# Transformer block: attention, routed experts, low-rank feed-forward, then two causal attentions

A Trainium2 kernel in Tile, and a series of changes to it. Each change is traced through the code, then its result is given.

Activations for eight batches stay in SBUF in `acc`. TensorE forms projections, scores and weighted sums in eight PSUM banks, which `share_banks` divides into rings; VectorE takes maxima, ScalarE takes exponentials and GpSimd does sums and masks. During the first attention a side stream computes expert affinities, scatters tokens into the DRAM buffer `hs_d`, and runs 23 expert blocks of 256 rows. The causal layer holds negated queries: a bank holds -s, the row maximum is added through a spare query row against a key row of ones, and `Exp` uses a scale of -0.25. Tile dependencies order readers after writers and govern the reuse of slots, while Python code order sets the order in which tiles of one tag are first written.

## The inputs

The reference program's inputs, by name, type and shape:

~~~text
L0_attn_x: float32 [8, 512, 256]
L0_attn_W_qkv: float32 [256, 768]
L0_attn_b_qkv: float32 [768]
L0_ffn_centroids: float32 [8, 256]
L0_ffn_ln_g: float32 [8, 256]
L0_ffn_ln_b: float32 [8, 256]
L0_ffn_w1: float32 [8, 1024, 256]
L0_ffn_b1: float32 [8, 1024]
L0_ffn_w2: float32 [8, 256, 1024]
L0_ffn_b2: float32 [8, 256]
L1_attn_Wqkv_w: float32 [768, 256]
L1_attn_Wqkv_b: float32 [768]
L1_attn_conv_w: float32 [256, 256, 3]
L1_attn_conv_b: float32 [256]
L1_attn_out_w: float32 [256, 256]
L1_attn_out_b: float32 [256]
L1_ffn_U1: float32 [256, 64]
L1_ffn_V1: float32 [64, 1024]
L1_ffn_b1: float32 [1024]
L1_ffn_U2: float32 [1024, 64]
L1_ffn_V2: float32 [64, 256]
L1_ffn_b2: float32 [256]
~~~

## The kernel

This version passes the check below. Parts that the changes do not touch are left out, as marked.

~~~python
from contextlib import ExitStack
import concourse.bass as bass
import concourse.tile as tile
from concourse import mybir
from concourse.bass import IndirectOffsetOnAxis
from concourse.masks import make_identity, make_upper_triangular
from concourse._compat import with_exitstack
F32 = mybir.dt.float32
BF16 = mybir.dt.bfloat16
I32 = mybir.dt.int32
AF = mybir.ActivationFunctionType
ALU = mybir.AluOpType
AX = mybir.AxisListType
ET = mybir.EngineType
PSUM = bass.MemoryType.PSUM
DRAM = bass.MemoryType.DRAM
P = 128
NB = 8
S = 512
D = 256
NC = S // P
NT = NB * NC
HG = 4
HD = 16
PH = 32
NE = 8
FF = 1024
NFC = FF // P
EPS = 1e-5
NEG = -1e30
TB = 256
NBLK = NB * S // TB + NE - 1
RANK = 64
STEPS = (8, 6)
LEAD = (12, 12)
EARLY = 4
MOE_PER_STEP = 2.08
LAG = 7
O_W1 = 0
O_W2 = O_W1 + 2 * FF
O_G = O_W2 + NFC * D
O_B = O_G + 2
O_B1 = O_B + 2
O_B2 = O_B1 + NFC
ROW = O_B2 + D
FIRST = (
    "s3 c1 n1 a0", "n2 f1 s4 s5", "n3 f2 a1 s6 s7 c2", "f3 a2 n4", "f4 a3 n5", "f5 a4 n6", "f6 a5 n7",
    "f7 a6 a7",
)
SECOND = (
    "g0 g1", "", "", "+0", "P0 g2", "+1", "P1 g3", "", "+2", "P2 g4", "+3", "P3 g5", "s0", "S0 s1", "S1 s2", "S2 s3",
    "S3", "c", "n0", "N0 n1", "f0 N1", "n2 f1", "N2", "n3 f2", "N3", "f3",
)
THIRD = (
    "+4", "P4 s4 g6", "S4 +5", "P5 s5 g7", "S5 +6", "P6 s6", "S6 +7", "P7 s7", "S7", "c", "n4", "N4 f4", "", "n5",
    "N5 f5", "", "n6", "N6 f6", "", "n7", "N7 f7",
)
SC_SEQ = (
# ... lines 59 to 62 left out
MX_SEQ = (
# ... lines 64 to 66 left out
AV_AT = (
# ... lines 68 to 70 left out
    def __init__(self, t):
        self.t = t
class Work:
    def __init__(self):
        self.due = []
        self.n = 0
        self.stream = iter(())
        self.gate = 0
        self.room = 0.0
    def add(self, earliest, deadline, cost, fn):
        self.due.append((deadline, self.n, earliest, cost, fn))
        self.n += 1
        self.due.sort(key=lambda d: d[:2])
    def first(self):
        while self.due and self.due[0][0] < 0:
            self.due.pop(0)[4]()
    def fill(self, t, per_step, most):
        self.room = min(self.room + per_step, 2 * per_step)
        n = 0
# ... lines 90 to 111 left out
    def drain(self):
        while self.due:
            self.due.pop(0)[4]()
        for _ in self.stream:
            pass
@with_exitstack
def block_kernel(ctx: ExitStack, tc: tile.TileContext, x, a0_wqk, a0_bqk, a0_wv, a0_bv, cent, experts,
# ... lines 119 to 123 left out
    const = ctx.enter_context(tc.tile_pool(name="const", bufs=1))
    big = ctx.enter_context(tc.tile_pool(name="big", bufs=NB))
    work = ctx.enter_context(tc.tile_pool(name="work", bufs=2))
    small = ctx.enter_context(tc.tile_pool(name="small", bufs=4))
    psum = ctx.enter_context(tc.tile_pool(name="psum", bufs=1, space=PSUM))
    dram = ctx.enter_context(tc.tile_pool(name="dram", bufs=1, space=DRAM))
    acc = []
    for b in range(NB):
        a = big.tile([P, NC, D], F32, tag="acc", name=f"acc{b}")
        nc.sync.dma_start(out=a, in_=xr[b])
        acc.append(a)
    ident = const.tile([P, P], F32, name="ident")
    make_identity(nc, ident)
    vbuf = []
    def value_buffer(pool):
        v = pool.tile([P, NC, 16, PH], F32, name=f"v{len(vbuf)}", bufs=1)
        nc.gpsimd.memset(v, 0.0)
        nc.gpsimd.memset(v[:, :, :, HD : HD + 1], 1.0)
        vbuf.append(v)
    for _ in range(2):
        value_buffer(const)
    banks = [psum.tile([P, S], F32, name=f"bank{i}") for i in range(8)]
    rings = {}
    def share_banks(**kinds):
        rings.update({k: list(v) for k, v in kinds.items()})
    def bank(kind="mm"):
        rings[kind].append(rings[kind].pop(0))
        return rings[kind][-1]
    def banks_first():
        share_banks(mx=banks[:4], mm=banks[4:])
    def banks_alone():
        share_banks(mx=banks[:3], sc=banks[3:6], av=banks[6:7], mm=banks[7:])
    def banks_last():
        share_banks(sc=banks[:5], av=banks[6:7], mm=banks[5:6] + banks[7:])
    def banks_experts():
        share_banks(mx=banks[:2], sc=banks[4:6], av=banks[6:7], mm=banks[2:4] + banks[7:])
    class Norms:
        def __init__(self, pool, bs, nm, twice):
            self.bs, self.nm, self.twice = bs, nm, twice
            n = len(bs) * NC
            self.mv = pool.tile([P, n, 2], F32, name=f"mv{nm}", bufs=1)
            self.rs = pool.tile([P, 2 if twice else 1, n], F32, name=f"rs{nm}", bufs=1)
            self.rs1 = pool.tile([P, n], F32, name=f"rs1{nm}", bufs=1) if twice else None
            self.nm2 = pool.tile([P, n], F32, name=f"nn{nm}", bufs=1) if twice else None
            self.nm_t = pool.tile([P, n], F32, name=f"nm{nm}", bufs=1)
        def stats(self, i, chunks=range(NC)):
            src = acc[self.bs[i]]
            st = small.tile([P, NC, 6], F32, tag="st", name=f"st{self.nm}_{i}_{chunks[0]}")
            for c in chunks:
                nc.vector.bn_stats(st[:, c, :], src[:, c, :])
                nc.vector.bn_aggr(self.mv[:, i * NC + c, :], st[:, c, :])
        def close(self):
            rs = self.rs
            nc.vector.tensor_scalar(rs[:, 0, :], self.mv[:, :, 1], EPS, None, ALU.add)
            if self.twice:
                nc.vector.tensor_scalar(rs[:, 1, :], self.mv[:, :, 1], 1.0 + EPS, EPS * EPS, ALU.mult, ALU.add)
            nc.scalar.activation(rs, rs, AF.Sqrt)
            nc.vector.reciprocal(rs, rs)
            if self.twice:
                nc.vector.scalar_tensor_tensor(self.nm2, self.mv[:, :, 0], -1.0, rs[:, 1, :], ALU.mult, ALU.mult)
                nc.vector.tensor_scalar(self.rs1, rs[:, 0, :], 1.0, None, ALU.add)
            nc.vector.scalar_tensor_tensor(self.nm_t, self.mv[:, :, 0], -1.0, rs[:, 0, :], ALU.mult, ALU.mult)
        def norm(self, i, dst, chunks=range(NC)):
            for c in chunks:
                n = i * NC + c
                nc.scalar.activation(
                    dst[:, c, :], acc[self.bs[i]][:, c, :], AF.Identity, bias=self.nm_t[:, n : n + 1],
                    scale=self.rs[:, 0, n : n + 1],
                )
    def to_features(src, dst, off, k, nm, eng=None):
        ps = bank()
        for c in range(NC):
            nc.tensor.transpose(ps[:, c * P : (c + 1) * P], src[:, c, k * P : (k + 1) * P], ident)
        if k == 0 and eng is None:
            nc.vector.tensor_copy(dst[:, k, off : off + S], ps)
        else:
            nc.scalar.copy(dst[:, k, off : off + S], ps)
    row_i = const.tile([P, 2], I32, name="row_i")
    nc.gpsimd.iota(row_i[:, 0:1], pattern=[[0, 1]], base=0, channel_multiplier=1)
    nc.vector.tensor_scalar(row_i[:, 1:2], row_i[:, 0:1], HD, None, ALU.bitwise_and)
    rows = const.tile([P, 2], F32, name="rows")
    nc.vector.tensor_scalar(rows[:, 0:1], row_i[:, 1:2], 0, None, ALU.is_equal)
    nc.vector.tensor_scalar(rows[:, 1:2], row_i[:, 1:2], 0, None, ALU.is_gt)
    less_rows = const.tile([P, 2], F32, name="less_rows")
    nc.vector.tensor_scalar(less_rows, rows, -1.0, None, ALU.mult)
    def take(ps, half, bias, dst, eng, rows=rows):
        if eng == "v":
            nc.vector.tensor_scalar(dst, ps, rows[:, half : half + 1], bias[:, half : half + 1], ALU.mult, ALU.add)
        else:
            nc.scalar.activation(
                dst, ps, AF.Identity, bias=bias[:, half : half + 1], scale=rows[:, half : half + 1]
            )
    def project(w, col, src, nm):
        ps = bank()
        for k in range(2):
            nc.tensor.matmul(
                ps, lhsT=w[:, k, col : col + P], rhs=src[:, k, :], start=(k == 0), stop=(k == 1)
            )
        return ps
    def values(w, bias, src, dst, h, nm):
        ps = bank()
        for j in range(2):
# ... lines 226 to 241 left out
    class Job:
        def __init__(self, nm, causal, scale, v, g, done, pool):
            self.nm, self.causal, self.scale, self.v, self.g, self.done = nm, causal, scale, v, g, done
            self.pool = pool
            self.q = self.k = None
            self.m = None
            self.seq = int(causal)
            self.shift_row = (HD, 0)[g % 2]
            self.e = {}
            self.av = None
        def scores(self, i):
            blocks, pr = MX_SEQ[self.causal][i]
            if i == 0:
                self.m = small.tile([P, NC, 4, 1], F32, tag="m", name=f"m{self.nm}")
# ... lines 256 to 261 left out
            mm = [
                [
                    lambda h=h, qc=qc, at=at, nk=nk: nc.tensor.matmul(
# ... lines 265 to 267 left out
                        start=True,
                        stop=True,
                    )
                    for h in (2 * pr, 2 * pr + 1)
                ]
                for qc, at, nk in reversed(parts)
            ]
            def after():
                for h in (2 * pr, 2 * pr + 1):
                    for qc, at, nk in parts:
                        src = heads[h % 2][:, at : at + nk]
                        if not self.causal:
                            nc.vector.tensor_reduce(self.m[:, qc, h, :], src, AX.X, ALU.max, negate=True)
                            continue
                        junk = l1.tile([P, S], BF16, tag="junk", name=f"jk{self.nm}_{qc}_{h}", bufs=1)
                        nc.vector.tensor_tensor_reduce(
                            out=junk[:, :nk], in0=src, in1=cmask[:, S - nk :], scale=-1.0, scalar=-3e38,
                            op0=ALU.add, op1=ALU.max, accum_out=self.m[:, qc, h, :],
                        )
            return mm, after
        def shift(self):
            ps = bank()
            nc.tensor.transpose(ps[0 : 4 * NC, 0:P], self.m.rearrange("p c h o -> p (c h o)"), ident)
            mT = small.tile([4 * NC, P], F32, tag="mT", name=f"mT{self.nm}")
            nc.vector.tensor_copy(mT, ps[0 : 4 * NC, 0:P])
            for c in range(NC):
                nc.sync.dma_start(out=self.q[self.shift_row : P : PH, c * P : (c + 1) * P], in_=mT[4 * c : 4 * c + 4, :])
        def exps(self, i):
            blocks, pr = SC_SEQ[self.seq][i]
            heads = [bank("sc") for _ in range(2)]
            parts, at = [], 0
            for kc in blocks:
                lo = kc * P if self.causal else 0
                parts.append((kc, at, lo))
                at += S - lo
            mm = [
                [
                    lambda h=h, kc=kc, at=at, lo=lo: nc.tensor.matmul(
                        heads[h % 2][:, at : at + S - lo],
                        lhsT=self.k[h * PH : (h + 1) * PH, kc * P : (kc + 1) * P],
                        rhs=self.q[h * PH : (h + 1) * PH, lo:],
                        start=True,
                        stop=True,
                    )
                    for h in (2 * pr, 2 * pr + 1)
                ]
                for kc, at, lo in reversed(parts)
            ]
            n = at
            def after():
                e = self.pool.tile(
                    [P, 2, n], F32, tag=f"e{blocks[0]}" if self.causal else "e", name=f"e{self.nm}_{i}",
                    bufs=3 if self.causal else 4,
                )
                for h in range(2):
                    if self.causal:
                        first = heads[h][:, : len(blocks) * P]
                        nc.scalar.activation(first, first, AF.Relu)
                    nc.scalar.activation(e[:, h, :], heads[h][:, :n], AF.Exp, scale=self.scale)
                if self.causal:
                    diag = e[:, :, : len(blocks) * P].rearrange("p h (b q) -> p h b q", q=P)
                    nc.gpsimd.affine_select(
                        out=diag, in_=diag, pattern=[[0, 2], [0, len(blocks)], [1, P]], compare_op=ALU.is_ge,
                        fill=0.0, base=0, channel_multiplier=-1,
                    )
                for kc, at, lo in parts:
                    self.e[kc, pr] = e[:, :, at : at + S - lo]
            return mm, after
        def attend(self, kc, first, last):
            if first:
                self.av = bank("av")
            lo = kc * P if self.causal else 0
            es = [self.e.pop((kc, pr)) for pr in range(2)]
            for h in range(4):
                nc.tensor.matmul(
                    self.av[h * PH : (h + 1) * PH, lo:],
                    lhsT=self.v[:, kc, 4 * self.g + h, :],
                    rhs=es[h // 2][:, h % 2, :],
                    start=first,
                    stop=last,
                )
# ... lines 349 to 359 left out
        def attend(t):
            for job, blocks, last in attends.pop(t, ()):
                for kc in blocks:
                    job.attend(kc, kc == 0, last and kc == blocks[-1])
                if last:
                    job.done(job, t)
# ... lines 366 to 394 left out
    def second(pieces):
        for p in pieces.split():
# ... lines 397 to 406 left out
            if do == "g":
                fgs[b] = mid.tile([P, NC, D], F32, tag="fg", name=f"fg{b}", bufs=2)
# ... lines 409 to 416 left out
            elif do in "+P":
                for c in range(2) if do == "+" else range(2, NC):
# ... lines 419 to 422 left out
                    )
            elif do in "sS":
                n.stats(n.bs.index(b), range(2) if do == "s" else range(2, NC))
            elif do in "nN":
                if do == "n":
                    yns[b] = work.tile([P, NC, D], F32, tag="o", name=f"yn{b}")
                n.norm(n.bs.index(b), yns[b], range(2) if do == "n" else range(2, NC))
            else:
                t = big.tile([P, 2, S], F32, tag="xT", name=f"yT{b}")
                for k in range(2):
                    to_features(yns[b], t, 0, k, f"c{b}")
                xT1.append(t)
    xT = []
    pos_i = const.tile([P, NT], I32, name="pos_i")
    alpha = const.tile([P, NT], F32, name="alpha")
    wrow_i = const.tile([P, NBLK], I32, name="wrow_i")
    hs_d = dram.tile([NBLK * TB, D], F32, name="hs_d")
    fs_d = dram.tile([NBLK * TB, D], F32, name="fs_d")
    xT1 = []
    mids = ExitStack()
    mid = mids.enter_context(tc.tile_pool(name="mid", bufs=1, side="right"))
    u1_sb = mid.tile([P, 2, 2, RANK], F32, name="u1_sb")
    v1_sb = mid.tile([P, FF], F32, name="v1_sb")
    v2_sb = mid.tile([P, D], F32, name="v2_sb")
    fb1_sb = mid.tile([P, NFC], F32, name="fb1_sb")
    u2_sb = mid.tile([P, NFC, RANK], F32, name="u2_sb")
    ob_sb = const.tile([P, D], F32, name="ob_sb")
    def load_ffn():
        for i in range(2):
            r = slice(i * RANK, (i + 1) * RANK)
            nc.sync.dma_start(out=u1_sb[:, :, i, :], in_=u1)
            nc.sync.dma_start(out=v1_sb[r, :], in_=v1)
            nc.sync.dma_start(out=v2_sb[r, :], in_=v2)
        nc.sync.dma_start(out=fb1_sb, in_=f_b1)
        nc.sync.dma_start(out=u2_sb, in_=u2)
    with ExitStack() as l0:
        w0 = l0.enter_context(tc.tile_pool(name="w0", bufs=1))
        q0 = l0.enter_context(tc.tile_pool(name="q0", bufs=4))
        wqk0 = w0.tile([P, 2, 2 * D], F32, name="wqk0")
        nc.scalar.dma_start(out=wqk0, in_=a0_wqk)
        bqk0 = w0.tile([P, 4, 2], F32, name="bqk0")
        nc.scalar.dma_start(out=bqk0, in_=a0_bqk)
        wv0 = w0.tile([P, 2, D], F32, name="wv0")
        nc.scalar.dma_start(out=wv0, in_=a0_wv)
        bv0 = w0.tile([P, D], F32, name="bv0")
        nc.scalar.dma_start(out=bv0, in_=a0_bv)
        cent_sb = w0.tile([P, 2, PH], F32, name="cent_sb")
# ... lines 470 to 472 left out
        pre = later.enter_context(tc.tile_pool(name="pre", bufs=1))
        aff = pre.tile([P, NT, NE], F32, name="aff")
        zeros = pre.tile([P, 2 * D], F32, name="zeros")
        nc.gpsimd.memset(zeros, 0.0)
        hs_z = hs_d.rearrange("(n p r) d -> n p (r d)", p=P, r=2)
        h0 = []
        firsts0 = {}
        def first_norm(norms, i):
            b = norms.bs[i]
            xn = work.tile([P, NC, D], F32, tag="o", name=f"xn{b}")
            norms.norm(i, xn)
            h = pre.tile([P, NC, D], F32, tag="h0", name=f"h0_{b}", bufs=NB)
            for c in range(NC):
                n = i * NC + c
                nc.gpsimd.tensor_scalar(
                    h[:, c, :], acc[b][:, c, :], norms.rs[:, 1, n : n + 1], norms.nm2[:, n : n + 1],
                    ALU.mult, ALU.add,
                )
                firsts0[b, c] = norms, n
            h0.append(h)
            return xn
        def first_sum(b, c):
            norms, n = firsts0[b, c]
            a = acc[b][:, c, :]
            nc.gpsimd.tensor_scalar(a, a, norms.rs1[:, n : n + 1], norms.nm_t[:, n : n + 1], ALU.mult, ALU.add)
        def first_features(b, xn):
            t = big.tile([P, 2, S], F32, tag="xT", name=f"xT{b}")
            for k in range(2):
                to_features(xn, t, 0, k, f"a{b}", "s")
            xT.append(t)
        def affinities(b):
            ps = bank()
            for k in range(2):
                for c in range(NC):
                    nc.tensor.matmul(
                        ps[c * PH : (c + 1) * PH, 0:P],
                        lhsT=cent_sb[:, k, :],
                        rhs=xT[b][:, k, c * P : (c + 1) * P],
                        start=(k == 0),
                        stop=(k == 1),
                    )
            affT = pre.tile([P, P], F32, tag="affT", name=f"affT{b}", bufs=2)
            nc.scalar.copy(affT, ps[:, 0:P])
            ps = bank()
            nc.tensor.transpose(ps[:, 0:P], affT, ident)
            nc.vector.tensor_copy(
                aff[:, b * NC : (b + 1) * NC, :], ps[:, 0:P].rearrange("p (c e) -> p c e", e=PH)[:, :, :NE]
            )
        def pt(shape, name, tag=None, bufs=1):
            return pre.tile(shape, F32, name=name, tag=tag or name, bufs=bufs)
        sh = [P, NT, NE]
        flat = "p t e -> p (t e)"
        iota_e = pt(sh, "iota_e")
        nc.gpsimd.iota(
            iota_e, pattern=[[0, NT], [1, NE]], base=0, channel_multiplier=0,
            allow_small_or_imprecise_dtypes=True,
        )
        thr = pt([P, NE, NB * S // TB], "thr")
        nc.gpsimd.iota(
            thr, pattern=[[0, NE], [TB, NB * S // TB]], base=0, channel_multiplier=0,
# ... lines 533 to 547 left out
        def routing():
            mx = pt([P, NT], "mx")
            nc.vector.tensor_reduce(mx, aff, AX.X, ALU.max)
            nc.scalar.activation(alpha, mx, AF.Exp, scale=-1.0)
            nc.vector.tensor_scalar(alpha, alpha, 1.0, None, ALU.add)
            nc.vector.reciprocal(alpha, alpha)
            eq = pt(sh, "eq", "place")
            nc.vector.tensor_tensor(eq, aff, mx.unsqueeze(2).to_broadcast(sh), ALU.is_equal)
            cand = pt(sh, "cand", "rank")
            nc.vector.scalar_tensor_tensor(
                cand.rearrange(flat), eq.rearrange(flat), -float(NE), iota_e.rearrange(flat), ALU.mult, ALU.add
            )
            idx = pt([P, NT], "idx")
            nc.vector.tensor_reduce(idx, cand, AX.X, ALU.min)
            nc.vector.tensor_scalar(idx, idx, float(NE), None, ALU.add)
            oh = pt(sh, "oh")
            nc.vector.tensor_tensor(oh, iota_e, idx.unsqueeze(2).to_broadcast(sh), ALU.is_equal)
            yield At(todo.t + 1)
            ps = bank()
            psr, pst = ps[:, : NT * NE], ps[:, NT * NE :]
            nc.tensor.matmul(psr, lhsT=upper, rhs=oh.rearrange(flat), start=True, stop=True)
            nc.tensor.matmul(pst, lhsT=all_one, rhs=oh.rearrange(flat), start=True, stop=True)
            tot = pt(sh, "tot_sb")
            nc.vector.tensor_copy(tot.rearrange(flat), pst)
# ... lines 572 to 601 left out
            nc.vector.tensor_tensor(place, place, start.unsqueeze(1).to_broadcast(sh), ALU.add)
            nc.vector.tensor_tensor(place, place, oh, ALU.mult)
            pos = pt([P, NT], "pos")
            nc.vector.tensor_reduce(pos, place, AX.X, ALU.add)
            nc.vector.tensor_copy(pos_i, pos)
            yield At(todo.t + 1)
            ge = pt([P, NBLK, NE], "ge")
            nc.vector.tensor_tensor(ge, iota_b, ends.unsqueeze(1).to_broadcast([P, NBLK, NE]), ALU.is_ge)
            wrow = pt([P, NBLK], "wrow")
            nc.vector.tensor_reduce(wrow, ge, AX.X, ALU.add)
            nc.vector.tensor_scalar(wrow, wrow, float(NE - 1), float(P), ALU.min, ALU.mult)
            nc.vector.tensor_scalar(wrow, wrow, iota_p, None, ALU.add)
            nc.vector.tensor_copy(wrow_i, wrow)
            for t in range(NT):
                nc.gpsimd.indirect_dma_start(
                    out=hs_d[:, :],
                    out_offset=IndirectOffsetOnAxis(ap=pos_i[:, t : t + 1], axis=0),
                    in_=h0[t // NC][:, t % NC, :],
                    in_offset=None,
                )
                first_sum(t // NC, t % NC)
                yield At(todo.t + 1)
        class Block:
            def __init__(self, moe, n):
                self.moe, self.n = moe, n
                self.w = moe.tile([P, ROW], F32, tag="w", name=f"w{n}")
                nc.gpsimd.indirect_dma_start(
                    out=self.w[:, :],
                    out_offset=None,
                    in_=experts,
                    in_offset=IndirectOffsetOnAxis(ap=wrow_i[:, n : n + 1], axis=0),
                )
                self.hs = moe.tile([P, TB // P, D], F32, tag="hs", name=f"hs{n}", bufs=1)
                nc.sync.dma_start(
                    out=self.hs, in_=hs_d[n * TB : (n + 1) * TB, :].rearrange("(j p) d -> p j d", p=P)
                )
            def features(self):
                n, w = self.n, self.w
                ps = bank()
                for k in range(2):
                    for j in range(TB // P):
                        nc.tensor.transpose(
                            ps[:, k * TB + j * P : k * TB + (j + 1) * P], self.hs[:, j, k * P : (k + 1) * P], ident
                        )
                self.hsT = self.moe.tile([P, 2, TB], F32, tag="hsT", name=f"hsT{n}", bufs=1)
                for k in range(2):
                    nc.vector.tensor_scalar(
                        self.hsT[:, k, :],
                        ps[:, k * TB : (k + 1) * TB],
                        w[:, O_G + k : O_G + k + 1],
                        w[:, O_B + k : O_B + k + 1],
                        ALU.mult,
                        ALU.add,
                    )
            def hidden(self, f2):
                n, w = self.n, self.w
                if f2 == 0:
                    self.hT = self.moe.tile([P, NFC, TB], F32, tag="hT", name=f"hT{n}", bufs=1)
# ... lines 660 to 679 left out
            def output(self, j):
# ... lines 681 to 690 left out
                if j == 0:
                    self.f = self.moe.tile([P, TB // P, D], F32, tag="f", name=f"f{n}", bufs=1)
                nc.vector.tensor_tensor(self.f[:, j, :], ps[:, 0:D], w[:, O_B2 : O_B2 + D], ALU.add)
                if j == 1:
                    nc.sync.dma_start(
                        out=fs_d[n * TB : (n + 1) * TB, :].rearrange("(j p) d -> p j d", p=P), in_=self.f
                    )
        def stream():
            of = {b: (n, i) for n in norms for i, b in enumerate(n.bs)}
            xns = {}
            def stats(b):
                of[b][0].stats(of[b][1])
            def norm(b):
                xns[b] = first_norm(*of[b])
            def features(b):
                first_features(b, xns.pop(b))
            def close(i):
                norms[i].close()
            do = {"s": stats, "c": close, "n": norm, "f": features, "a": affinities}
            for t, pieces in enumerate(FIRST):
                for p in pieces.split():
                    do[p[0]](int(p[1]))
                if t == 1:
                    for n in range(NBLK):
                        nc.sync.dma_start(out=hs_z[n], in_=zeros)
                yield At(t + 1)
            yield from routing()
            later.close()
            moe = later.enter_context(tc.tile_pool(name="moe", bufs=2, reuse_waits="tile"))
            load_ffn()
            nc.sync.dma_start(out=ob_sb, in_=out_b)
            fb2_sb = work.tile([P, D], F32, tag="og", name="fb2_sb")
            nc.sync.dma_start(out=fb2_sb, in_=f_b2)
            nc.gpsimd.tensor_tensor(ob_sb, ob_sb, fb2_sb, ALU.add)
            nxt = Block(moe, 0)
            yield At(todo.t + 5)
            banks_experts()
            nxt.features()
            yield 0.5
            for n in range(NBLK):
                blk = nxt
# ... lines 732 to 747 left out
        def l0_done(job, t):
            tr = work.tile([P, 16, PH], F32, tag="av_sb", name=f"avt{job.nm}")
            nc.vector.transpose(tr, job.av.rearrange("p (a s) -> p s a", s=16))
            rec = small.tile([P, 16, 1], F32, tag="rec", name=f"rec{job.nm}")
            nc.vector.reciprocal(rec, tr[:, :, HD : HD + 1])
            o = work.tile([P, D], F32, tag="og", name=f"og{job.nm}")
            nc.vector.tensor_tensor(
                o.rearrange("p (s d) -> p s d", d=HD), tr[:, :, 0:HD], rec.to_broadcast([P, 16, HD]), ALU.mult
            )
            a = acc[job.b][:, job.g, :]
            nc.gpsimd.tensor_tensor(a, a, o, ALU.add)
# ... lines 759 to 764 left out
        def l0_project(i, which):
            b, g = divmod(i, HG)
            c = 2 * which + g // 2
            ps = project(wqk0, c * P, xT[b], f"{'qk'[which]}0_{i}")
            for n in range(2):
                job = jobs[i + n]
                t = q0.tile([P, S], F32, tag="qk"[which], name=f"{'qk'[which]}{job.nm}")
                take(ps, n, bqk0[:, c, :], t, "vs"[which])
                if which == 0:
                    job.q = t
                else:
                    job.k = t
# ... lines 777 to 789 left out
        norms = [Norms(pre, bs, nm, True) for bs, nm in (((0,), "a"), ((1, 2, 3), "b"), ((4, 5, 6, 7), "e"))]
        norms[0].stats(0)
        norms[0].close()
        first_features(0, first_norm(norms[0], 0))
        for i in range(2):
            norms[1].stats(i)
        todo.stream = stream()
        run(jobs, todo, 0, MOE_PER_STEP, 99)
        later.close()
    w1p = ctx.enter_context(tc.tile_pool(name="w1p", bufs=1, reuse_waits="tile"))
    def load(shape, src, name):
        t = w1p.tile(shape, F32, name=name)
        nc.sync.dma_start(out=t, in_=src)
        return t
    bqk1 = load([P, 4, 2], a1_bqk, "bqk1")
    nc.vector.tensor_scalar(bqk1[:, 0:2, :], bqk1[:, 0:2, :], -1.0, None, ALU.mult)
    wqk1 = load([P, 2, 2 * D], a1_wqk, "wqk1")
    wv1 = load([P, 2, D], a1_wv, "wv1")
    bv1 = load([P, D], a1_bv, "bv1")
    cw_sb = load([P, 2, 3, D], conv_w, "cw_sb")
    cb_sb = load([P, 2, 2], conv_b, "cb_sb")
    nc.vector.tensor_scalar(cb_sb, cb_sb, -1.0, None, ALU.mult)
    ow_sb = load([P, 2, D], out_w, "ow_sb")
    with tc.tile_pool(name="ffn", bufs=1, side="right", reuse_waits="tile") as ffn:
        def ffn_in(b):
            ps = bank()
            for k in range(2):
                nc.tensor.matmul(
                    ps, lhsT=u1_sb[:, k, :, :].rearrange("p i r -> p (i r)"), rhs=xT1[b][:, k, :],
                    start=(k == 0), stop=(k == 1),
                )
            pT = ffn.tile([P, S], F32, tag="pT", name=f"pT{b}", bufs=2)
            nc.vector.tensor_copy(pT, ps)
            return pT
        def ffn_hidden(b, c2, pT):
# ... lines 825 to 830 left out
            hT = ffn.tile([P, 2, S], F32, tag="hT", name=f"gT{b}_{c2}", bufs=3)
# ... lines 832 to 836 left out
            return hT
        def ffn_rank(pq, c2, hT):
            for i in range(2):
                nc.tensor.matmul(
                    pq[i * RANK : (i + 1) * RANK, :], lhsT=u2_sb[:, 2 * c2 + i, :], rhs=hT[:, i, :],
                    start=(c2 == 0), stop=(c2 == NFC // 2 - 1),
                )
        def ffn_out(b, pq):
            qT = ffn.tile([P, S], F32, tag="qT", name=f"fqT{b}", bufs=2)
            nc.vector.tensor_copy(qT, pq)
            for h in range(2):
                ps = bank()
                for j in range(2):
                    c = 2 * h + j
                    nc.tensor.matmul(
                        ps[:, j * D : (j + 1) * D], lhsT=qT[:, c * P : (c + 1) * P], rhs=v2_sb, start=True, stop=True
                    )
                a = acc[b][:, 2 * h : 2 * h + 2, :].rearrange("p c d -> p (c d)")
                nc.vector.tensor_tensor(a, a, ps, ALU.add)
# ... lines 856 to 862 left out
        for n, (b, c2) in enumerate(pairs):
# ... lines 864 to 873 left out
            if c2 == NFC // 2 - 1:
                ffn_out(b, pq)
    mids.close()
    banks_alone()
    l1 = ctx.enter_context(tc.tile_pool(name="l1", bufs=2, reuse_waits="tile"))
    q1 = ctx.enter_context(tc.tile_pool(name="q1", bufs=5, reuse_waits="tile"))
    ctxT = []
    for i in range(2):
        t = l1.tile([P, 2, S + 2], F32, tag=f"ctxT{i}", name=f"ctxT{i}", bufs=1)
        nc.gpsimd.memset(t[:, :, 0:1], 0.0)
        nc.gpsimd.memset(t[:, :, S + 1 : S + 2], 0.0)
        ctxT.append(t)
    cmask = l1.tile([P, S], F32, name="cmask", bufs=1)
    nc.gpsimd.memset(cmask, 0.0)
    nc.gpsimd.affine_select(
        out=cmask[:, S - P :], in_=cmask[:, S - P :], pattern=[[-1, P]], compare_op=ALU.is_ge, fill=-NEG, base=0,
        channel_multiplier=1,
    )
    value_buffer(l1)
    o1 = {}
    todo1 = Work()
    def l1_project(n, which):
        b, g = divmod(n, HG)
        c = 2 * which + g // 2
        ps = project(wqk1, c * P, xT1[b], f"{'qk'[which]}1_{n}")
        for i in range(2):
            job = firsts[n + i]
            t = q1.tile(
                [P, S], F32, tag="qk"[which], name=f"{'qk'[which]}{job.nm}", bufs=(8, 12)[which]
            )
            take(ps, i, bqk1[:, c, :], t, "vs"[which], (less_rows, rows)[which])
            if which == 0:
                job.q = t
            else:
                job.k = t
    def convolve(n, half):
        b, g = divmod(n, HG)
        c = g // 2
        lo, w = half * S // 2, S // 2
        ps = bank()
        for k in range(2):
            for tap in range(3):
                nc.tensor.matmul(
                    ps[:, :w],
                    lhsT=cw_sb[:, k, tap, c * P : (c + 1) * P],
                    rhs=ctxT[b % 2][:, k, tap + lo : tap + lo + w],
                    start=(k == 0 and tap == 0),
                    stop=(k == 1 and tap == 2),
                )
        for i in range(2):
            job = seconds[n + i]
            if half == 0:
                job.q = q1.tile([P, S], F32, tag="q", name=f"q{job.nm}", bufs=8)
                job.k = firsts[n + i].k
            take(ps[:, :w], i, cb_sb[:, c, :], job.q[:, lo : lo + w], "v", less_rows)
    def to_tokens(job, av_sb):
        ps = bank()
        for qc in range(NC):
            nc.tensor.transpose(ps[:, qc * P : (qc + 1) * P], av_sb[:, qc * P : (qc + 1) * P], ident)
        pv = ps.rearrange("p (c h r) -> p c h r", h=4, r=PH)
        rec = small.tile([P, NC, 4, 1], F32, tag="rec", name=f"rec{job.nm}")
        nc.vector.reciprocal(rec, pv[:, :, :, HD : HD + 1])
        nc.vector.tensor_tensor(
            job.o[:, :, 64 * job.g : 64 * job.g + 64].rearrange("p c (h d) -> p c h d", d=HD),
            pv[:, :, :, 0:HD],
            rec.to_broadcast([P, NC, 4, HD]),
            ALU.mult,
        )
    def l1_done(job, t):
        if job.g == 0:
            o1[job.key, job.b] = work.tile([P, NC, D], F32, tag="o", name=f"o{job.nm}")
        job.o = o1[job.key, job.b]
        av_sb = work.tile([P, S], F32, tag="av_sb", name=f"avs{job.nm}")
# ... lines 947 to 955 left out
        cT = l1.tile([P, 2, S], F32, tag="cT", name=f"cT{b}", bufs=1)
        for k in range(2):
            todo1.add(t + 2 + k, t + 5, 0.5, lambda k=k: to_features(o, cT, 0, k, f"e{b}"))
        def project_out(h):
# ... lines 960 to 976 left out
            if h == 1:
                nc.sync.dma_start(out=outr[b], in_=acc[b])
        for h in range(2):
            todo1.add(t + 6, t + 12 + h, 1.75, lambda h=h: project_out(h))
    firsts, seconds, jobs = [], [], []
    def l1_job(key, n):
        b, g = divmod(n, HG)
        if key == 1 and g == 0:
            nc.gpsimd.tensor_tensor(acc[b], acc[b], ob_sb.unsqueeze(1).to_broadcast([P, NC, D]), ALU.add)
        job = Job(f"{key}_{b}_{g}", True, -0.25, vbuf[b % 3], g, l1_done, l1)
        job.b, job.key = b, key
        job.t0 = t0 = STEPS[1] * len(jobs)
        jobs.append(job)
        todo1.add(t0 + STEPS[1], t0 + STEPS[1] + 1, 0.2, job.shift)
        if key == 1:
            firsts.append(job)
            if n % 2 == 0:
                for which in range(2):
                    todo1.add(t0 - 6, t0 - 3 + which, 1.75, lambda which=which: l1_project(n, which))
            if g == 0:
                for h in range(2):
# ... lines 998 to 1014 left out
def _pairs(a):
    return a.reshape(*a.shape[:-1], 2, 2, 4, HD).swapaxes(-3, -2).reshape(*a.shape[:-1], D)
def _halves(b, np, one=0):
    h = _pairs(b).reshape(2, 4, 2, HD)
    out = np.zeros((2, 4, 2, HD, 2), b.dtype)
    for i in range(2):
        out[:, :, i, :, i] = h[:, :, i]
        out[:, :, 1 - i, 0, i] = one
    return out.reshape(2, P, 2).transpose(1, 0, 2)
def _rows(a):
    return a.reshape(2, P, -1).transpose(1, 0, 2)
def _layout(i, np):
    def qkv(w, b):
        wqk = np.concatenate([_pairs(w[:, :D]), _pairs(w[:, D : 2 * D])], axis=1)
        bqk = np.concatenate([_halves(b[:D], np), _halves(b[D : 2 * D], np, 1)], axis=1)
        return _rows(wqk), bqk, _rows(w[:, 2 * D :]), wide(b[2 * D :])
    def wide(a):
        return np.broadcast_to(a[None, :], (P, a.shape[0]))
# ... lines 1033 to 1035 left out
    def per_part(a):
        return a.reshape(NE, -1, P).transpose(0, 2, 1)
# ... lines 1038 to 1067 left out
def kernel(**inputs):
# ... lines 1069 to 1073 left out
    for name, a in _layout(inputs, np).items():
        a = np.ascontiguousarray(a)
        arrays[f"in_{name}"] = a
        args.append(nc.dram_tensor(f"in_{name}", a.shape, mybir.dt.from_np(a.dtype), kind="ExternalInput").ap())
    args.append(nc.dram_tensor("out_0", (NB, S, D), F32, kind="ExternalOutput").ap())
# ... lines 1079 to 1083 left out
~~~

## The check

Each version is built for the chip and then run in the instruction-level simulator with its race detector on. The run must end, and the outputs must be finite and agree with the reference within bounds. A version can fail by a data race (a PSUM bank conflict among them), a semaphore race, a deadlock, NaN or inf, wrong values, a read of memory that it has not written, or a refusal by the build. The simulator fills memory that was never written with NaN and refuses most reads of bytes that still belong to an earlier tile. Tile gives a tile its slot at its first write; tiles of one tag take their slots in the order in which the code first writes them, while other ready work may be reordered; a deadlock over slots is found when the kernel is built.

## Change 1, to the kernel above

This one passes the check and is taken as given; a later change starts from it.

~~~diff
--- before.py
+++ after.py
@@ -134,6 +134,15 @@
         acc.append(a)
     ident = const.tile([P, P], F32, name="ident")
     make_identity(nc, ident)
+    ident_bf = const.tile([P, P], BF16, name="ident_bf")
+    nc.vector.tensor_copy(ident_bf, ident)
+    mask_t = const.tile([P, 2 * P], BF16, name="mask_t")
+    nc.gpsimd.memset(mask_t, 0.0)
+    for i in range(2):
+        half = mask_t[:, i * P : (i + 1) * P]
+        nc.gpsimd.affine_select(
+            out=half, in_=half, pattern=[[1, P]], compare_op=ALU.is_ge, fill=NEG, base=0, channel_multiplier=-1
+        )
     vbuf = []
     def value_buffer(pool):
         v = pool.tile([P, NC, 16, PH], F32, name=f"v{len(vbuf)}", bufs=1)
~~~

## Change 2, on top of change 1

~~~diff
--- before.py
+++ after.py
@@ -290,7 +290,7 @@
                             continue
                         junk = l1.tile([P, S], BF16, tag="junk", name=f"jk{self.nm}_{qc}_{h}", bufs=1)
                         nc.vector.tensor_tensor_reduce(
-                            out=junk[:, :nk], in0=src, in1=cmask[:, S - nk :], scale=-1.0, scalar=-3e38,
+                            out=junk[:, :nk], in0=src, in1=cmask[:, S - nk :], scale=1.0, scalar=-3e38,
                             op0=ALU.add, op1=ALU.max, accum_out=self.m[:, qc, h, :],
                         )
             return mm, after
@@ -298,7 +298,10 @@
             ps = bank()
             nc.tensor.transpose(ps[0 : 4 * NC, 0:P], self.m.rearrange("p c h o -> p (c h o)"), ident)
             mT = small.tile([4 * NC, P], F32, tag="mT", name=f"mT{self.nm}")
-            nc.vector.tensor_copy(mT, ps[0 : 4 * NC, 0:P])
+            if self.causal:
+                nc.vector.tensor_scalar(mT, ps[0 : 4 * NC, 0:P], -1.0, None, ALU.mult)
+            else:
+                nc.vector.tensor_copy(mT, ps[0 : 4 * NC, 0:P])
             for c in range(NC):
                 nc.sync.dma_start(out=self.q[self.shift_row : P : PH, c * P : (c + 1) * P], in_=mT[4 * c : 4 * c + 4, :])
         def exps(self, i):
@@ -315,8 +318,8 @@
                         heads[h % 2][:, at : at + S - lo],
                         lhsT=self.k[h * PH : (h + 1) * PH, kc * P : (kc + 1) * P],
                         rhs=self.q[h * PH : (h + 1) * PH, lo:],
-                        start=True,
-                        stop=True,
+                        start=kc == blocks[-1],
+                        stop=not self.causal,
                     )
                     for h in (2 * pr, 2 * pr + 1)
                 ]
@@ -324,21 +327,18 @@
             ]
             n = at
             def after():
+                if self.causal:
+                    for h in range(2):
+                        nc.tensor.matmul(
+                            heads[h][:, : len(blocks) * P], lhsT=ident_bf, rhs=mask_t[:, : len(blocks) * P],
+                            start=False, stop=True,
+                        )
                 e = self.pool.tile(
                     [P, 2, n], F32, tag=f"e{blocks[0]}" if self.causal else "e", name=f"e{self.nm}_{i}",
                     bufs=3 if self.causal else 4,
                 )
                 for h in range(2):
-                    if self.causal:
-                        first = heads[h][:, : len(blocks) * P]
-                        nc.scalar.activation(first, first, AF.Relu)
                     nc.scalar.activation(e[:, h, :], heads[h][:, :n], AF.Exp, scale=self.scale)
-                if self.causal:
-                    diag = e[:, :, : len(blocks) * P].rearrange("p h (b q) -> p h b q", q=P)
-                    nc.gpsimd.affine_select(
-                        out=diag, in_=diag, pattern=[[0, 2], [0, len(blocks)], [1, P]], compare_op=ALU.is_ge,
-                        fill=0.0, base=0, channel_multiplier=-1,
-                    )
                 for kc, at, lo in parts:
                     self.e[kc, pr] = e[:, :, at : at + S - lo]
             return mm, after
@@ -811,13 +811,11 @@
         nc.sync.dma_start(out=t, in_=src)
         return t
     bqk1 = load([P, 4, 2], a1_bqk, "bqk1")
-    nc.vector.tensor_scalar(bqk1[:, 0:2, :], bqk1[:, 0:2, :], -1.0, None, ALU.mult)
     wqk1 = load([P, 2, 2 * D], a1_wqk, "wqk1")
     wv1 = load([P, 2, D], a1_wv, "wv1")
     bv1 = load([P, D], a1_bv, "bv1")
     cw_sb = load([P, 2, 3, D], conv_w, "cw_sb")
     cb_sb = load([P, 2, 2], conv_b, "cb_sb")
-    nc.vector.tensor_scalar(cb_sb, cb_sb, -1.0, None, ALU.mult)
     ow_sb = load([P, 2, D], out_w, "ow_sb")
     with tc.tile_pool(name="ffn", bufs=1, side="right", reuse_waits="tile") as ffn:
         def ffn_in(b):
@@ -895,7 +893,7 @@
     cmask = l1.tile([P, S], F32, name="cmask", bufs=1)
     nc.gpsimd.memset(cmask, 0.0)
     nc.gpsimd.affine_select(
-        out=cmask[:, S - P :], in_=cmask[:, S - P :], pattern=[[-1, P]], compare_op=ALU.is_ge, fill=-NEG, base=0,
+        out=cmask[:, S - P :], in_=cmask[:, S - P :], pattern=[[-1, P]], compare_op=ALU.is_ge, fill=NEG, base=0,
         channel_multiplier=1,
     )
     value_buffer(l1)
@@ -910,7 +908,7 @@
             t = q1.tile(
                 [P, S], F32, tag="qk"[which], name=f"{'qk'[which]}{job.nm}", bufs=(8, 12)[which]
             )
-            take(ps, i, bqk1[:, c, :], t, "vs"[which], (less_rows, rows)[which])
+            take(ps, i, bqk1[:, c, :], t, "vs"[which])
             if which == 0:
                 job.q = t
             else:
@@ -934,7 +932,7 @@
             if half == 0:
                 job.q = q1.tile([P, S], F32, tag="q", name=f"q{job.nm}", bufs=8)
                 job.k = firsts[n + i].k
-            take(ps[:, :w], i, cb_sb[:, c, :], job.q[:, lo : lo + w], "v", less_rows)
+            take(ps[:, :w], i, cb_sb[:, c, :], job.q[:, lo : lo + w], "v")
     def to_tokens(job, av_sb):
         ps = bank()
         for qc in range(NC):
@@ -992,7 +990,7 @@
         b, g = divmod(n, HG)
         if key == 1 and g == 0:
             nc.gpsimd.tensor_tensor(acc[b], acc[b], ob_sb.unsqueeze(1).to_broadcast([P, NC, D]), ALU.add)
-        job = Job(f"{key}_{b}_{g}", True, -0.25, vbuf[b % 3], g, l1_done, l1)
+        job = Job(f"{key}_{b}_{g}", True, 0.25, vbuf[b % 3], g, l1_done, l1)
         job.b, job.key = b, key
         job.t0 = t0 = STEPS[1] * len(jobs)
         jobs.append(job)
~~~

The change un-negates the causal scores and replaces the Relu and `affine_select` with a BF16 matmul that adds `mask_t` in PSUM. Two things are to be checked: whether in each `heads` bank only the first matmul issued clears the written-bits and `mask_t` lands on the diagonal blocks alone, and whether `job.q`, its biases, `cmask`, `mT` and the exponent's scale all agree in sign.

`mm` is built over `reversed(parts)`, so the first entry for each bank is the block `blocks[-1]`, the only one for which `start=kc == blocks[-1]` is true. The PSUM page of the Trainium skill says such a matmul clears the bits of the whole 2 KiB bank, and that a matmul without the flag overwrites where the bit is clear and adds where it is set. Another block writes its own disjoint columns and overwrites; the mask matmul in `after` meets set bits and adds. With `ident_bf` as `lhsT` it adds `mask_t` itself: 0 where q >= p, `NEG` elsewhere. Columns `: len(blocks) * P` are those where the deleted `affine_select` applied the same test, so only diagonal blocks change.

`job.q` and both biases are now positive, so the bank holds s. `cmask` adds `NEG` and `scale=1.0` keeps sign, so `self.m` is the visible maximum. `mT` is its negative, giving s - max, at most 0, and the 0.25 scale keeps weights at most 1. A masked entry becomes exp(-2.5e29), which is 0, so the Relu has nothing left to guard.

Verdict: it passes the check.

Result: the version passed the check.

## Change 3, to the kernel above

~~~diff
--- before.py
+++ after.py
@@ -886,7 +886,7 @@
     cmask = l1.tile([P, S], F32, name="cmask", bufs=1)
     nc.gpsimd.memset(cmask, 0.0)
     nc.gpsimd.affine_select(
-        out=cmask[:, S - P :], in_=cmask[:, S - P :], pattern=[[-1, P]], compare_op=ALU.is_ge, fill=-NEG, base=0,
+        out=cmask[:, S - P :], in_=cmask[:, S - P :], pattern=[[-1, P]], compare_op=ALU.is_ge, fill=NEG, base=0,
         channel_multiplier=1,
     )
     value_buffer(l1)
@@ -901,7 +901,7 @@
             t = q1.tile(
                 [P, S], F32, tag="qk"[which], name=f"{'qk'[which]}{job.nm}", bufs=(8, 12)[which]
             )
-            take(ps, i, bqk1[:, c, :], t, "vs"[which], (less_rows, rows)[which])
+            take(ps, i, bqk1[:, c, :], t, "vs"[which])
             if which == 0:
                 job.q = t
             else:
~~~

The change fills the masked part of `cmask` with `NEG` and makes `l1_project` use the default `rows` for queries as well as keys. Two things are to be checked: whether the scores from `job.q`, with the bias in `bqk1`, have the sign that the Relu and the -0.25 scale require, and whether `cmask` under `scale=-1.0` keeps masked keys out of the maximum in `self.m`.

For queries, `l1_project` now scales by positive `rows`, while `bqk1[:, 0:2, :]` is still multiplied by -1. The query is projection minus bias, so its scores s' are neither the true scores nor their negatives. Under `scale=-1.0` an unmasked row would give `self.m` = -min(s'), and the exponent -0.25 * (s' - min) favours the lowest score. That is wrong but finite, with a largest weight of 1.

The masked part of `cmask` is now -1e30, and `tensor_tensor_reduce` negates the sum, so a masked key contributes +1e30 to the maximum. In each 128-row diagonal block, rows 0 to 126 have a masked key and only row 127 has none. For those 127 rows `self.m` is 1e30. The shift adds it to every key's score, the Relu keeps it, and `Exp` of -0.25 * 1e30 is 0 for all keys. The ones column of the values then sums to 0, `nc.vector.reciprocal(rec, pv[:, :, :, HD : HD + 1])` gives infinity on 127 of 128 partitions, and the multiply in `to_tokens` reads it in the layer's first job. The sign fault by itself keeps the denominator at 1 or more, so `cmask` breaks first.

Verdict: it produces NaN or inf.

Result: the version produced NaN or inf.

~~~text
NonfiniteError: rec1_0_0_6760 has 32512 nonfinite elements, 99.21875%
~~~

## Change 4, on top of change 2

~~~diff
--- before.py
+++ after.py
@@ -213,9 +213,7 @@
     rows = const.tile([P, 2], F32, name="rows")
     nc.vector.tensor_scalar(rows[:, 0:1], row_i[:, 1:2], 0, None, ALU.is_equal)
     nc.vector.tensor_scalar(rows[:, 1:2], row_i[:, 1:2], 0, None, ALU.is_gt)
-    less_rows = const.tile([P, 2], F32, name="less_rows")
-    nc.vector.tensor_scalar(less_rows, rows, -1.0, None, ALU.mult)
-    def take(ps, half, bias, dst, eng, rows=rows):
+    def take(ps, half, bias, dst, eng):
         if eng == "v":
             nc.vector.tensor_scalar(dst, ps, rows[:, half : half + 1], bias[:, half : half + 1], ALU.mult, ALU.add)
         else:
@@ -811,6 +809,7 @@
         nc.sync.dma_start(out=t, in_=src)
         return t
     bqk1 = load([P, 4, 2], a1_bqk, "bqk1")
+    nc.vector.tensor_scalar(bqk1[:, 0:2, :], bqk1[:, 0:2, :], -1.0, None, ALU.mult)
     wqk1 = load([P, 2, 2 * D], a1_wqk, "wqk1")
     wv1 = load([P, 2, D], a1_wv, "wv1")
     bv1 = load([P, D], a1_bv, "bv1")
~~~

The change deletes `less_rows` and the `rows` parameter of `take`, and multiplies the query part of `bqk1` by -1 after its load. Two things are to be checked: whether the bias that `take` adds from `bqk1` has the same sign as the projection scaled by `rows`, and whether no remaining caller names `less_rows` or passes `take` a sixth argument.

`_layout` builds `bqk` as the query halves followed by the key halves, so `bqk1[:, 0:2, :]` is the query bias, and `l1_project` with `which == 0` reads it through `c = g // 2`. The added line multiplies it by -1. `take` multiplies the projection by `rows`, which is 1 in the job's own half, and adds this bias, so `job.q` is projection minus bias where projection plus bias is wanted. Each score of a job in `firsts` is off by -2 * (bias . k). That term changes with the key, so the softmax does not cancel it. The maximum and `mT` are taken from the same shifted scores and the scale of 0.25 is positive, so every weight stays finite and at most 1. Nothing stops on the way, and the false weights travel through the value sums into the output.

The callers hold. `l0_project`, `l1_project` and `convolve` each pass five arguments in the version it starts from, and `less_rows` appears only in the two deleted lines. The keys' bias in `bqk1[:, 2:4, :]`, with its row of ones, and `cb_sb` are untouched. The fault is the query bias sign alone.

Verdict: it gives wrong values.

Result: the version gave wrong values.

~~~text
output 0 (8, 512, 256): relative error 2.067e-01 (under 2e-2 is asked for); farthest at (1, 137, 53): -9.957223892211914 for 16.827714920043945
~~~

## Change 5, on top of change 2

~~~diff
--- before.py
+++ after.py
@@ -44,8 +44,8 @@
 O_B2 = O_B1 + NFC
 ROW = O_B2 + D
 FIRST = (
-    "s3 c1 n1 a0", "n2 f1 s4 s5", "n3 f2 a1 s6 s7 c2", "f3 a2 n4", "f4 a3 n5", "f5 a4 n6", "f6 a5 n7",
-    "f7 a6 a7",
+    "s3 c1 n1 a0", "n2 f1 s4 s5 b0", "n3 f2 a1 s6 s7 c2", "f3 a2 n4 b1", "f4 a3 n5 b2", "f5 a4 n6 b3", "f6 a5 n7 b4",
+    "f7 a6 a7 b5", "b6 b7",
 )
 SECOND = (
     "g0 g1", "", "", "+0", "P0 g2", "+1", "P1 g3", "", "+2", "P2 g4", "+3", "P3 g5", "s0", "S0 s1", "S1 s2", "S2 s3",
@@ -213,9 +213,7 @@
     rows = const.tile([P, 2], F32, name="rows")
     nc.vector.tensor_scalar(rows[:, 0:1], row_i[:, 1:2], 0, None, ALU.is_equal)
     nc.vector.tensor_scalar(rows[:, 1:2], row_i[:, 1:2], 0, None, ALU.is_gt)
-    less_rows = const.tile([P, 2], F32, name="less_rows")
-    nc.vector.tensor_scalar(less_rows, rows, -1.0, None, ALU.mult)
-    def take(ps, half, bias, dst, eng, rows=rows):
+    def take(ps, half, bias, dst, eng):
         if eng == "v":
             nc.vector.tensor_scalar(dst, ps, rows[:, half : half + 1], bias[:, half : half + 1], ALU.mult, ALU.add)
         else:
@@ -509,6 +507,7 @@
             for k in range(2):
                 to_features(xn, t, 0, k, f"a{b}", "s")
             xT.append(t)
+        affTs = {}
         def affinities(b):
             ps = bank()
             for k in range(2):
@@ -520,8 +519,11 @@
                         start=(k == 0),
                         stop=(k == 1),
                     )
-            affT = pre.tile([P, P], F32, tag="affT", name=f"affT{b}", bufs=2)
+            affT = pre.tile([P, P], F32, tag="affT", name=f"affT{b}", bufs=3)
             nc.scalar.copy(affT, ps[:, 0:P])
+            affTs[b] = affT
+        def by_token(b):
+            affT = affTs.pop(b)
             ps = bank()
             nc.tensor.transpose(ps[:, 0:P], affT, ident)
             nc.vector.tensor_copy(
@@ -571,7 +573,7 @@
             nc.vector.tensor_scalar(idx, idx, float(NE), None, ALU.add)
             oh = pt(sh, "oh")
             nc.vector.tensor_tensor(oh, iota_e, idx.unsqueeze(2).to_broadcast(sh), ALU.is_equal)
-            yield At(todo.t + 1)
+            yield At(todo.t + 2)
             ps = bank()
             psr, pst = ps[:, : NT * NE], ps[:, NT * NE :]
             nc.tensor.matmul(psr, lhsT=upper, rhs=oh.rearrange(flat), start=True, stop=True)
@@ -715,7 +717,7 @@
                 first_features(b, xns.pop(b))
             def close(i):
                 norms[i].close()
-            do = {"s": stats, "c": close, "n": norm, "f": features, "a": affinities}
+            do = {"s": stats, "c": close, "n": norm, "f": features, "a": affinities, "b": by_token}
             for t, pieces in enumerate(FIRST):
                 for p in pieces.split():
                     do[p[0]](int(p[1]))
~~~

The change moves the affinity transpose into `by_token`, run in later steps of a longer `FIRST`, delays a step of `routing`, and drops `less_rows`. Two things are to be checked: whether the three `affT` slots hold each tile until its `by_token` has read it, in the order `FIRST` writes them, and whether `aff` is filled for all eight batches before `routing` reads it.

`affinities` writes `affT` from ScalarE and `by_token` reads it in a transpose. With `bufs=3`, tile b takes the slot of tile b - 3 at its first write. In `FIRST`, counting entries from 0, `a3` in entry 4 needs `b0` from entry 1; `a4` in 5 needs `b1` from 3; `a5` in 6 needs `b2` from 4; `a6` in 7 needs `b3` from 5; `a7` in 7 needs `b4` from 6. Every reader is written before the tile that takes over its slot. The tightest point is `"f7 a6 a7 b5"`, where tiles 5, 6 and 7 are all unread and fill exactly three slots. `affTs` keeps each handle under its batch until `by_token` pops it.

`by_token(b)` fills `aff[:, b * NC : (b + 1) * NC, :]`, four columns a batch. Entries 1 and 3 to 8 hold `b0` to `b7` once each, so all 32 columns are written by the end of `FIRST`. `yield from routing()` comes after that loop, and its first reader, `nc.vector.tensor_reduce(mx, aff, AX.X, ALU.max)`, depends on those copies. `At(todo.t + 2)` only delays the matmuls that read the finished `oh` and the routing steps after them. The remaining calls of `take` pass five arguments, so `less_rows` is not missed.

Verdict: it passes the check.

Result: the version passed the check.
